# A change to a kernel

A Trainium2 kernel in raw Bass. Each change is traced through the code before it is run; then its result is given, and at the end why.

## The inputs

The reference program's inputs, by name, type and shape:

~~~text
L0_attn_hidden_states: float32 [8, 512, 512]
L0_attn_Wq: float32 [512, 2048]
L0_attn_Wk: float32 [512, 512]
L0_attn_Wv: float32 [512, 512]
L0_attn_Wo: float32 [2048, 512]
L0_ffn_router_w: float32 [32, 512]
L0_ffn_e_bias: float32 [32]
L0_ffn_W_gate: float32 [32, 512, 256]
L0_ffn_W_up: float32 [32, 512, 256]
L0_ffn_W_down: float32 [32, 256, 512]
L0_ffn_shared_gate: float32 [512, 512]
L0_ffn_shared_up: float32 [512, 512]
L0_ffn_shared_down: float32 [512, 512]
~~~

## The kernel

This version passes the check below. Parts that the changes do not touch are left out, as marked.

~~~python
from contextlib import ExitStack
import concourse.bass as bass
import numpy as np
from concourse import mybir
P = 128
F32 = mybir.dt.float32
BF16 = mybir.dt.bfloat16
FP16 = mybir.dt.float16
I32 = mybir.dt.int32
U32 = mybir.dt.uint32
ALU = mybir.AluOpType
ACT = mybir.ActivationFunctionType
AX_X = mybir.AxisListType.X
DM = 512
DC = DM // P
# ... lines 16 to 18 left out
DH = 128
HALF = DH // 2
SEQ = 512
NT = SEQ // P
# ... lines 23 to 29 left out
THREE = ((0, 0), (0, 1), (1, 0))
X_SCALE = 2.0 ** 10
W_SCALE = 2.0 ** 10
O_SCALE = 2.0 ** 8
def attention_phase(nc, x, w_q, w_k, w_v, w_o, consts, x2, acc, rows):
    B = x.shape[0]
    QK = (G + 1) * DH
    with ExitStack() as ctx:
        def sb(name, shape, dt=F32):
            return ctx.enter_context(nc.sbuf_tensor(name, shape, dt))
        def sem(name):
            return ctx.enter_context(nc.semaphore(name))
        wq = [sb(f"wq_{n}", [P, DC, HEADS * DH], FP16) for n in ("high", "low")]
        wkv = [sb(f"wkv_{n}", [P, DC, KV, 2 * DH], FP16) for n in ("high", "low")]
        wo = [sb(f"wo_{n}", [P, HEADS, DM], FP16) for n in ("high", "low")]
# ... lines 45 to 57 left out
        o_t = [sb(f"o_t_{n}", [P, G, SEQ], FP16) for n in ("high", "low")]
        x_in = sb("x_in", [P, NT, DM])
        x_acc = sb("x_acc", [P, NT, DM])
        x_t = [sb(f"x_t_{n}", [P, DC, SEQ], FP16) for n in ("high", "low")]
# ... lines 62 to 83 left out
        bn = sb("bn", [P, NT, 6])
# ... lines 85 to 89 left out
        tr_ps = [ctx.enter_context(nc.psum_tensor(f"tr_ps{n}", [P, 512], F32)) for n in range(2)]
# ... lines 91 to 95 left out
        w_high = sem("w_high")
        w_low = sem("w_low")
        masks_cast = sem("masks_cast")
        x_loaded = sem("x_loaded")
# ... lines 100 to 102 left out
        stats_step = sem("stats_step")
# ... lines 104 to 432 left out
        def _(dve):
# ... lines 434 to 466 left out
            def x_low(b, i, bank):
                dve.wait_ge(x_high_ready, NT * b + i + 1)
                nc.vector.scalar_tensor_tensor(out=x_t[1][:, :, i * P:(i + 1) * P],
                                               in0=bank[:].rearrange("p (c t) -> p c t", c=DC), scalar=X_SCALE,
                                               in1=x_t[0][:, :, i * P:(i + 1) * P], op0=ALU.mult,
                                               op1=ALU.subtract).then_inc(x_t_ready, 1)
# ... lines 473 to 561 left out
            def residual(c, b, g, tiles, bank=None):
                for i in tiles:
                    dve.wait_ge(projected, NT * c + PROJECTION.index(i) + 1)
                    if g:
                        dve.wait_ge(x2_added[i % 2], NT // 2 * c)
                    else:
                        dve.wait_ge(acc_loaded, 16 * (b + 1))
                    nc.vector.scalar_tensor_tensor(out=x_acc[:, i, :], in0=(bank or score_ps[i % 2])[:],
                                                   scalar=0.5 / (O_SCALE * W_SCALE), in1=x_acc[:, i, :], op0=ALU.mult,
                                                   op1=ALU.add).then_inc(x2_added[i % 2], 1)
# ... lines 572 to 637 left out
        def _(pe):
# ... lines 639 to 776 left out
            def unit(c, b, g, prepare, more):
# ... lines 778 to 780 left out
                held = c is not None and g > 0
# ... lines 782 to 843 left out
E_ = 32
GROUPS = 8
TOP_GROUPS = 3
K = 4
FF = 256
FC = FF // P
SH = 512
SC = SH // P
# ... lines 852 to 857 left out
def slot_tiles(cap):
    n = -(-cap // P)
    assert cap % n == 0
    return n, cap // n
AT_TOKEN = DM
# ... lines 863 to 877 stand in the diff
        return self.room[:, n, 0, :].rearrange("p (c i) -> p c i", c=DC)
    def up(self, n):
        return self.room[:, n, 1, :].rearrange("p (c i) -> p c i", c=DC)
    def down(self, n):
        return self.room[:, n, 2, :].rearrange("p (c d) -> p c d", c=FC)
# ... lines 883 to 894 stand in the diff
    cap = capacity(T)
    GE = E_ // GROUPS
    RING = 3
    PICK_STEPS = 19
    PLACE_STEPS = 9
    with ExitStack() as ctx:
        def sb(name, shape, dt=F32):
            return ctx.enter_context(nc.sbuf_tensor("r_" + name, shape, dt))
        def sem(name):
            return ctx.enter_context(nc.semaphore("r_" + name))
        ident = held.ident
        before = sb("before", [P, P])
# ... lines 907 to 912 left out
        which = sb("which", [P, E_])
# ... lines 914 to 928 stand in the diff
        rstd = sb("rstd", [P, NT])
# ... lines 930 to 957 left out
        tr_ps = [ctx.enter_context(nc.psum_tensor(f"r_tr_ps{n}", [P, 512], F32)) for n in range(2)]
        gate_ps = [ctx.enter_context(nc.psum_tensor(f"r_gate_ps{n}", [P, 512], F32)) for n in range(2)]
        up_ps = [ctx.enter_context(nc.psum_tensor(f"r_up_ps{n}", [P, 512], F32)) for n in range(2)]
        down_ps = gate_ps
# ... lines 962 to 967 left out
        shared_loaded = sem("shared_loaded")
# ... lines 969 to 975 stand in the diff
        h_step = sem("h_step")
        h_high_ready = sem("h_high_ready")
        h_low_ready = sem("h_low_ready")
        down_done = sem("down_done")
        summed = sem("summed")
        base_stored = sem("base_stored")
        stats_step = sem("stats_step")
        root_step = sem("root_step")
        newton_step = sem("newton_step")
        yn_ready = sem("yn_ready")
        yn_turned = sem("yn_turned")
        y_t_ready = sem("y_t_ready")
        y_high_ready = sem("y_high_ready")
# ... lines 989 to 998 left out
        token_copied = sem("token_copied")
# ... lines 1000 to 1010 stand in the diff
            for to, w in zip(raw, (shared_gate, shared_up, shared_down)):
                sp.dma_start(to, w.rearrange("(r p) n -> p r n", p=P)).then_inc(shared_loaded, 16)
            sp.dma_start(rw[:], router_w).then_inc(loaded, 16)
            sp.dma_start(bias[:], e_bias.partition_broadcast(P)).then_inc(loaded, 16)
            sp.dma_start(first[:], consts["first"].partition_broadcast(P)).then_inc(loaded, 16)
            sp.dma_start(which[:], consts["which"].partition_broadcast(P)).then_inc(loaded, 16)
# ... lines 1017 to 1045 stand in the diff
                    pool.wait_ge(down_done, NT * b)
                pool.wait_ge(h_high_ready, SC * b + f + 1)
                nc.gpsimd.tensor_tensor(h_part[1][:, f, :], h[:, f, :], h_part[0][:, f, :], ALU.subtract).then_inc(h_low_ready, 1)
            def copy_tokens(b):
                if b >= RING:
                    pool.wait_ge(scattered, ONE_SCATTER * (b - RING + 1))
                nc.gpsimd.tensor_copy(yn[b % RING][:, :, AT_TOKEN:AT_TOKEN + 1],
                                      token[:, b * NT:(b + 1) * NT].unsqueeze(2)).then_inc(token_copied, 1)
            def scatter(b, some):
                pool.wait_ge(rest_cleared, RING)
                pool.wait_ge(token_copied, b + 1)
                pool.wait_ge(yn_ready, NT * (b + 1))
                pool.wait_ge(slots_ready, b + 1)
                for n in some:
                    i, k = n // K, n % K
                    pool.indirect_dma_start(rows_dram, bass.IndirectOffsetOnAxis(ap=sk_i[:, i, k:k + 1], axis=0),
                                            yn[b % RING][:, i, :], None, bounds_check=E_ * cap - 1,
                                            oob_is_err=False).then_inc(scattered, 16)
            for n in range(RING):
                nc.gpsimd.memset(yn[n][:, :, AT_SLOTS + K:ROW], 0.0).then_inc(rest_cleared, 1)
            y_low(0)
            for b in range(B):
# ... lines 1068 to 1081 stand in the diff
            act.preload_act_table_set("natural_log_exp_and_others")
            def root(b):
                act.wait_ge(stats_step, (2 * NT + 1) * (b + 1))
                nc.scalar.activation(rstd[:], vpe[:], ACT.Ln).then_inc(root_step, 1)
                act.wait_ge(root_step, 2 * b + 1)
# ... lines 1087 to 1098 stand in the diff
                    for q in range(4):
                        m = 4 * n + q
                        act.wait_ge(w_turned, m + 1)
                        nc.scalar.activation(turned_w[n][0][:, :, q * P:(q + 1) * P], gate_ps[m % 2][:].rearrange("p (c t) -> p c t", c=4),
                                             ACT.Copy, scale=W_SCALE).then_inc(w_high_ready, 1)
# ... lines 1104 to 1107 left out
            def features(b):
                for i in range(NT):
                    act.wait_ge(yn_turned, NT * b + i + 1)
                    if b:
                        act.wait_ge(logits_done, b)
# ... lines 1113 to 1121 stand in the diff
                if m >= 2:
                    act.wait_ge(h_step, 2 * (m - 1))
                nc.scalar.activation(sig[:, f % 2, :], gate_ps[f % 2][:], ACT.Sigmoid, scale=1.0 / (X_SCALE * W_SCALE)).then_inc(sig_ready, 1)
            def h_high(b, f):
                act.wait_ge(h_step, 2 * (SC * b + f + 1))
                if b:
                    act.wait_ge(down_done, NT * b)
                nc.scalar.copy(h_part[0][:, f, :], h[:, f, :]).then_inc(h_high_ready, 1)
# ... lines 1130 to 1136 left out
            nc.scalar.copy(rw_t[:], tr_ps[0][:, 0:DC * E_].rearrange("p (c e) -> p c e", e=E_)).then_inc(rw_ready, 1)
            norm(0)
            weights_high()
            features(0)
# ... lines 1141 to 1165 stand in the diff
            pe.wait_ge(cast, 3)
            for d in range(DC):
                ins = nc.tensor.transpose(tr_ps[0][:, d * E_:(d + 1) * E_], rw[:, d * P:(d + 1) * P], ident[0:E_, 0:E_])
# ... lines 1169 to 1179 left out
            def turn(b):
                for i in range(NT):
                    pe.wait_ge(yn_ready, NT * b + i + 1)
                    if NT * b + i >= 2:
                        pe.wait_ge(y_high_ready, NT * b + i - 1)
                    for d in range(DC):
                        ins = nc.tensor.transpose(tr_ps[i % 2][:, d * P:(d + 1) * P], yn[b % RING][:, i, d * P:(d + 1) * P], ident[:])
                    ins.then_inc(yn_turned, 1)
# ... lines 1188 to 1206 left out
            def gate_up(b, f):
                m = SC * b + f
                if f < 2:
                    if b:
                        pe.wait_ge(summed, NT * b - 1 + f)
                        pe.wait_ge(h_step, 2 * SC * b)
                else:
                    pe.wait_ge(h_step, 2 * (m - 1))
                pe.wait_ge(y_low_ready, NT * (b + 1))
# ... lines 1216 to 1222 stand in the diff
                for f in chunks:
                    for n, (h_, w_) in enumerate(THREE):
                        ins = nc.tensor.matmul(down_ps[i % 2][:], h_part[h_][:, f, i * P:(i + 1) * P], sd[w_][:, f, :],
                                               start=(f == 0 and n == 0), stop=(f == SC - 1 and n == 2))
                if chunks[-1] == SC - 1:
                    ins.then_inc(down_done, 1)
# ... lines 1229 to 1265 stand in the diff
                for i in range(NT):
                    nc.vector.bn_aggr(mv[:, i, :], bn[:, i, :]).then_inc(stats_step, 1)
                dve.wait_ge(stats_step, base + 2 * NT)
                nc.vector.tensor_scalar(vpe[:], mv[:, :, 1], EPS, None, ALU.add).then_inc(stats_step, 1)
# ... lines 1270 to 1373 left out
            def silu_product(b, f):
                m = SC * b + f
                dve.wait_ge(sig_ready, m + 1)
                nc.vector.tensor_tensor(sig[:, f % 2, :], sig[:, f % 2, :], gate_ps[f % 2][:], ALU.mult).then_inc(h_step, 1)
                dve.wait_ge(h_step, 2 * m + 1)
                dve.wait_ge(up_done, m + 1)
                if b:
# ... lines 1381 to 1393 stand in the diff
            nc.vector.memset(ones_b[:], 1.0).then_inc(cast, 1)
            nc.vector.memset(seen[:], 0.0).then_inc(cast, 1)
# ... lines 1396 to 1410 left out
            best_groups(0)
# ... lines 1412 to 1418 stand in the diff
                    picks(0)
# ... lines 1420 to 1426 stand in the diff
                    placing(0)
                    slots(0)
# ... lines 1429 to 1442 stand in the diff
    XS = 4
    w_gate, w_up, w_down = w
    out_rows = out.rearrange("b t d -> (b t) d")
    with ExitStack() as ctx:
        def sb(name, shape, dt=F32):
            return ctx.enter_context(nc.sbuf_tensor("e_" + name, shape, dt))
        def sem(name):
            return ctx.enter_context(nc.semaphore("e_" + name))
        def sems(name, n):
            return [sem(f"{name}{i}") for i in range(n)]
        def banks(name):
            return [ctx.enter_context(nc.psum_tensor(f"e_{name}{n}", [P, 512], F32)) for n in range(2)]
# ... lines 1455 to 1459 left out
        yo = [sb(f"yo{n}", [ct, n_ct, DM]) for n in range(XS)]
        wg_part, wu_part, wd_part = ([[sb(f"{name}{n}_{part}", shape, FP16) for part in ("high", "low")] for n in range(2)]
                                     for name, shape in (("wg", [P, DC, FF]), ("wu", [P, DC, FF]), ("wd", [P, FC, DM])))
        xp_t = [[sb(f"xp_t{n}_{part}", [P, DC, cap], FP16) for part in ("high", "low")] for n in range(2)]
# ... lines 1464 to 1470 stand in the diff
        w_high = sem("w_high")
        w_low = sem("w_low")
        x_high_ready = sem("x_high_ready")
        h_high_ready = sem("h_high_ready")
        h_low_ready = sem("h_low_ready")
        mine_step = sem("mine_step")
        share_ready = sem("share_ready")
        added = sem("added")
        copied_out = sem("copied_out")
        turned = sem("turned")
        xp_ready = sem("xp_ready")
        gate_done = sem("gate_done")
        up_done = sem("up_done")
        sig_ready = sem("sig_ready")
# ... lines 1485 to 1491 stand in the diff
                          acc_dram[part].rearrange("(p r) d -> p (r d)", p=P)).then_inc(copied_out, 16)
        block = ctx.enter_context(nc.Block())
        @block.sync
        def _(sp):
            def load_x(e):
                if e >= XS:
                    sp.wait_ge(turned, n_ct * (e - XS + 1))
                    sp.wait_ge(share_ready, e - XS + 1)
# ... lines 1500 to 1511 stand in the diff
        def _(pool):
            def weigh(e):
                n = e % XS
                pool.wait_ge(x_loaded[n], 16 * (e // XS + 1))
# ... lines 1516 to 1525 left out
                nc.gpsimd.tensor_tensor(mine[n][:, :, 0:2], mine[n][:, :, 0:2], mine[n][:, :, 2:4], ALU.add).then_inc(mine_step, 1)
# ... lines 1527 to 1529 left out
            def add(e):
                n = e % XS
# ... lines 1532 to 1547 stand in the diff
            act.preload_act_table_set("sigmoid_and_others")
            def up_high(e):
                act.wait_ge(held.up_loaded[e % SETS], 32 * (e // SETS + 1))
                if e >= 2:
                    act.wait_ge(up_done, e - 1)
                for whole, part in ((held.gate(e % SETS), wg_part), (held.up(e % SETS), wu_part)):
                    nc.scalar.activation(part[e % 2][0][:], whole, ACT.Copy, scale=W_SCALE).then_inc(w_high, 1)
            def down_high(e):
                act.wait_ge(held.down_loaded[e % SETS], 16 * (e // SETS + 1))
                if e >= 2:
                    act.wait_ge(down_done, n_ct * (e - 1))
                nc.scalar.activation(wd_part[e % 2][0][:], held.down(e % SETS), ACT.Copy, scale=W_SCALE).then_inc(w_high, 1)
            def copy_turned(e):
                for j in range(n_ct):
                    act.wait_ge(turned, n_ct * e + j + 1)
                    nc.scalar.activation(xp_t[e % 2][0][:, :, j * ct:(j + 1) * ct],
                                         tr_ps[j % 2][:, 0:DC * ct].rearrange("p (c t) -> p c t", c=DC),
                                         ACT.Copy, scale=X_SCALE).then_inc(x_high_ready, 1)
            def copy_down(e):
                act.wait_ge(share_ready, e + 1)
                if e >= XS:
                    act.wait_ge(added, ONE_ADD * (e - XS + 1))
                for j in range(n_ct):
# ... lines 1571 to 1594 stand in the diff
        def _(dve):
            def low(part, whole, scale):
                return nc.vector.scalar_tensor_tensor(out=part[1], in0=whole, scalar=scale, in1=part[0], op0=ALU.mult,
                                                      op1=ALU.subtract)
            def up_low(e):
# ... lines 1600 to 1630 stand in the diff
        def _(pe):
            def turn(e):
                n = e % XS
                pe.wait_ge(x_loaded[n], 16 * (e // XS + 1))
                for j in range(n_ct):
                    if n_ct * e + j >= 2:
                        pe.wait_ge(xp_ready, n_ct * e + j - 1)
                    for d in range(DC):
                        ins = nc.tensor.transpose(tr_ps[j % 2][:, d * ct:(d + 1) * ct], xg[n][:, j, 0:DM].rearrange("p (q c) -> p c q", c=DC)[:, d, :],
                                                  ident[0:ct, 0:ct])
# ... lines 1641 to 1660 stand in the diff
                    for f in range(FC):
                        for m, (h_, w_) in enumerate(THREE):
                            ins = nc.tensor.matmul(down_ps[j % 2][0:ct, :], h_part[e % 2][h_][:, f, j * ct:(j + 1) * ct],
# ... lines 1664 to 1671 stand in the diff
                if e:
                    down(e - 1)
            down(E_ - 1)
# ... lines 1675 to 1685 left out
def host_constants2(T):
    cap = capacity(T)
# ... lines 1688 to 1703 left out
def block_kernel(nc, a, consts, out):
    x = a["L0_attn_hidden_states"]
    B = x.shape[0]
    T = B * SEQ
# ... lines 1708 to 1722 stand in the diff
        "L0_ffn_shared_down"]
def kernel(**inputs):
# ... lines 1725 to 1727 left out
    arrays, ins, consts = {}, {}, {}
    for name in _INS:
        a = np.ascontiguousarray(inputs[name])
        arrays[f"in_{name}_dram"] = a
        ins[name] = nc.dram_tensor(f"in_{name}_dram", a.shape, mybir.dt.from_np(a.dtype), kind="ExternalInput").ap()
    shape = inputs["L0_attn_hidden_states"].shape
    for name, a in host_constants2(shape[0] * shape[1]).items():
        arrays[f"const_{name}_dram"] = a
        consts[name] = nc.dram_tensor(f"const_{name}_dram", a.shape, mybir.dt.from_np(a.dtype), kind="ExternalInput").ap()
# ... lines 1737 to 1740 left out
~~~

## The check

Each version is built for the chip and then run in the instruction-level simulator with its race detector on. The run must end, and the outputs must be finite and agree with the reference within bounds. A version can fail by a data race, a semaphore race, a deadlock, NaN or inf, wrong values, a read of memory that it has not written, or a refusal by the build. The simulator fills memory that was never written with NaN and refuses most reads of bytes that still belong to an earlier tile. The race detector takes semaphore waits and drains, with what follows from them, as order. Queue order serves between TensorE's matmuls and transposes, except in the row-tile case below; on another engine it does not order a compute instruction's write after an earlier compute instruction's read, whatever the distance. It also counts as data races, when nothing orders them, two engines on one PSUM bank and 32-partition quadrant, reads included; two matmuls from different row tiles of one tiling mode into one bank and quadrant; and two Pool instructions in which different Q7 cores both read or both write the same 16 partitions, the cores being counted from each operand's start partition. A wait on an engine's compute instruction covers its earlier compute instructions. Most reads of SBUF or PSUM bytes last written under another tensor's name are refused, padding included.

## Change 1, to the kernel above

~~~diff
--- before.py
+++ after.py
@@ -863,15 +863,21 @@
 AT_WEIGHTS = DM + 1
 AT_SLOTS = AT_WEIGHTS + K
 ROW = DM + 16
-SETS = 5
+SETS = 4
+EARLY = 5
+PIECES = 2 * 4
+Y_RING = 5
 class Held:
-    def __init__(self, nc, ctx, cap):
+    def __init__(self, nc, ctx, cap, tokens):
         n_ct, ct = slot_tiles(cap)
         def sb(name, shape, dt=F32):
             return ctx.enter_context(nc.sbuf_tensor("held_" + name, shape, dt))
         self.room = sb("expert_w", [P, SETS, 3, DC * FF])
         self.ident = sb("ident", [P, P])
         self.own = sb("own", [ct, n_ct, E_])
+        self.token_i = sb("token_i", [P, tokens // P], I32)
+        self.shared_w = [[sb(f"w_t{n}_{part}", [P, 4, DM], FP16) for part in ("high", "low")] for n in range(3)]
+        self.y_part = [[sb(f"y{n}_{part}", [P, DC, SEQ], FP16) for part in ("high", "low")] for n in range(Y_RING)]
         self.up_loaded = [ctx.enter_context(nc.semaphore(f"expert_up_loaded{n}")) for n in range(SETS)]
         self.down_loaded = [ctx.enter_context(nc.semaphore(f"expert_down_loaded{n}")) for n in range(SETS)]
     def gate(self, n):
@@ -883,12 +889,14 @@
     def tail_room(self, n):
         flat = self.room[:, SETS - 2:SETS, :, :].rearrange("p n m w -> p (n m w)")
         return flat[:, n * 4 * DM:(n + 1) * 4 * DM].rearrange("p (r d) -> p r d", d=DM)
-def load_expert(eng, held, w_gate, w_up, w_down, e):
+def load_up(eng, held, w_gate, w_up, e):
     n = e % SETS
     eng.dma_start(held.gate(n), w_gate[e].rearrange("(p c) i -> p c i", p=P)).then_inc(held.up_loaded[n], 16)
     eng.dma_start(held.up(n), w_up[e].rearrange("(p c) i -> p c i", p=P)).then_inc(held.up_loaded[n], 16)
+def load_down(eng, held, w_down, e):
+    n = e % SETS
     eng.dma_start(held.down(n), w_down[e].rearrange("(p c) d -> p c d", p=P)).then_inc(held.down_loaded[n], 16)
-def routing_phase(nc, x2, router_w, e_bias, shared_gate, shared_up, shared_down, consts, acc_dram, rows_dram, held,
+def routing_phase(nc, x2, router_w, e_bias, shared_gate, shared_up, shared_down, consts, rows_dram, held,
                   w_gate, w_up, w_down):
     B = x2.shape[0]
     T = B * SEQ
@@ -914,15 +922,16 @@
         lower = sb("lower", [P, GROUPS, GROUPS])
         token = sb("token", [P, T // P])
         raw = [held.tail_room(n) for n in range(3)]
-        turned_w = [[sb(f"w_t{n}_{part}", [P, 4, DM], FP16) for part in ("high", "low")] for n in range(3)]
+        turned_w = held.shared_w
         sg, su, sd = turned_w
-        xr = [sb(f"xr{n}", [P, NT, DM]) for n in range(RING)]
+        xr = [sb(f"xr{n}", [P, NT, DM]) for n in range(2)]
         yn = [sb(f"yn{n}", [P, NT, ROW]) for n in range(RING)]
         sig = sb("sig", [P, 2, SEQ])
         h = sb("h", [P, SC, SEQ])
         h_part = [sb(f"h_{part}", [P, SC, SEQ], FP16) for part in ("high", "low")]
         y_t = sb("y_t", [P, DC, SEQ])
-        y_part = [[sb(f"y{n}_{part}", [P, DC, SEQ], FP16) for part in ("high", "low")] for n in range(2)]
+        y_part = held.y_part
+        x_sum = sb("x_sum", [P, NT, DM])
         bn = sb("bn", [P, NT, 6])
         mv = sb("mv", [P, NT, 2])
         vpe = sb("vpe", [P, NT])
@@ -969,7 +978,8 @@
         w_turned = sem("w_turned")
         w_high_ready = sem("w_high_ready")
         w_ready = sem("w_ready")
-        x_loaded = [sem(f"x_loaded{n}") for n in range(RING)]
+        x_loaded = [sem(f"x_loaded{n}") for n in range(2)]
+        x_sum_loaded = sem("x_sum_loaded")
         gate_done = sem("gate_done")
         up_done = sem("up_done")
         sig_ready = sem("sig_ready")
@@ -1000,11 +1010,16 @@
         scattered = sem("scattered")
         ALL_LOADS = 16 * 9
         ONE_SCATTER = 16 * NT * K
+        IN_STAGE = EARLY * PIECES // B
+        assert IN_STAGE * B == EARLY * PIECES and IN_STAGE >= 5
+        def place(b, n):
+            q = IN_STAGE * b + n
+            return q // PIECES, q % PIECES
         block = ctx.enter_context(nc.Block())
         @block.sync
         def _(sp):
             def load_x(b):
-                sp.dma_start(xr[b % RING][:], x2[b].rearrange("(i p) d -> p i d", p=P)).then_inc(x_loaded[b % RING], 16)
+                sp.dma_start(xr[b % 2][:], x2[b].rearrange("(i p) d -> p i d", p=P)).then_inc(x_loaded[b % 2], 16)
             load_x(0)
             for to, name in ((ident, "ident"), (before, "before")):
                 sp.dma_start(to[:], consts[name]).then_inc(loaded, 16)
@@ -1017,29 +1032,43 @@
             sp.dma_start(lower[:], consts["lower"].partition_broadcast(P)).then_inc(loaded, 16)
             sp.dma_start(token[:], consts["token"]).then_inc(loaded, 16)
             sp.dma_start(held.own[:], consts["own"]).then_inc(loaded, 16)
-            for b in range(1, min(RING, B)):
-                load_x(b)
+            if B > 1:
+                load_x(1)
+            def load_sum(q):
+                if q:
+                    sp.wait_ge(base_stored, 16 * q)
+                sp.dma_start(x_sum[:], x2[q].rearrange("(i p) d -> p i d", p=P)).then_inc(x_sum_loaded, 16)
+            def store_sum(q):
+                sp.wait_ge(summed, NT * (q + 1))
+                sp.dma_start(x2[q].rearrange("(i p) d -> p i d", p=P), x_sum[:]).then_inc(base_stored, 16)
+            load_sum(0)
             for b in range(B):
+                if b + 2 < B:
+                    sp.wait_ge(yn_ready, NT * (b + 1))
+                    load_x(b + 2)
                 if b == max(B - 3, 0):
                     sp.wait_ge(w_ready, 12)
                     for e in range(SETS):
-                        load_expert(sp, held, w_gate, w_up, w_down, e)
-                sp.wait_ge(summed, NT * (b + 1))
-                sp.dma_start(acc_dram[b * SEQ:(b + 1) * SEQ, :].rearrange("(i p) d -> p i d", p=P), xr[b % RING][:]).then_inc(base_stored, 16)
-                if b + RING < B:
-                    sp.wait_ge(base_stored, 16 * (b + 1))
-                    load_x(b + RING)
-            sp.wait_ge(base_stored, 16 * B)
+                        load_up(sp, held, w_gate, w_up, e)
+                        load_down(sp, held, w_down, e)
+                for n in range(IN_STAGE):
+                    q, part = place(b, n)
+                    if part == PIECES - 1:
+                        store_sum(q)
+                        if q + 1 < EARLY:
+                            load_sum(q + 1)
+            sp.wait_ge(base_stored, 16 * EARLY)
         @block.gpsimd
         def _(pool):
             pool.wait_ge(loaded, ALL_LOADS)
+            nc.gpsimd.tensor_copy(held.token_i[:], token[:])
             def y_low(b):
                 for i in range(NT):
                     t = slice(i * P, (i + 1) * P)
-                    if b >= 2:
-                        pool.wait_ge(up_done, SC * (b - 1))
+                    if b >= Y_RING:
+                        pool.wait_ge(up_done, SC * (b - Y_RING + 1))
                     pool.wait_ge(y_high_ready, NT * b + i + 1)
-                    nc.gpsimd.tensor_tensor(y_part[b % 2][1][:, :, t], y_t[:, :, t], y_part[b % 2][0][:, :, t],
+                    nc.gpsimd.tensor_tensor(y_part[b % Y_RING][1][:, :, t], y_t[:, :, t], y_part[b % Y_RING][0][:, :, t],
                                             ALU.subtract).then_inc(y_low_ready, 1)
             def h_low(b, f):
                 if b:
@@ -1068,14 +1097,11 @@
                 if b < B - 1:
                     y_low(b + 1)
                 copy_tokens(b)
-                h_low(b, 0)
-                scatter(b, range(0, 3))
-                h_low(b, 1)
-                scatter(b, range(3, 9))
-                h_low(b, 2)
-                scatter(b, range(9, 10))
-                h_low(b, 3)
-                scatter(b, range(10, NT * K))
+                for n, some in enumerate((range(0, 3), range(3, 8), range(8, 10), range(10, 12), range(12, NT * K))):
+                    q, part = place(b, n)
+                    if part < SC:
+                        h_low(q, part)
+                    scatter(b, some)
             pool.wait_ge(scattered, ONE_SCATTER * B)
         @block.scalar
         def _(act):
@@ -1087,12 +1113,12 @@
                 nc.scalar.activation(rstd[:], rstd[:], ACT.Exp, scale=-0.5).then_inc(root_step, 1)
             def norm(b):
                 act.wait_ge(newton_step, 9 * (b + 1))
-                act.wait_ge(x_loaded[b % RING], 16 * (b // RING + 1))
+                act.wait_ge(x_loaded[b % 2], 16 * (b // 2 + 1))
                 if b >= RING:
                     act.wait_ge(scattered, ONE_SCATTER * (b - RING + 1))
                     act.wait_ge(yn_turned, NT * (b - RING + 1))
                 for i in range(NT):
-                    nc.scalar.activation(yn[b % RING][:, i, 0:DM], xr[b % RING][:, i, :], ACT.Identity,
+                    nc.scalar.activation(yn[b % RING][:, i, 0:DM], xr[b % 2][:, i, :], ACT.Identity,
                                          scale=rstd[:, i:i + 1], bias=shift[:, i:i + 1]).then_inc(yn_ready, 1)
             def weights_high():
                 for n in range(3):
@@ -1113,9 +1139,9 @@
                         act.wait_ge(y_low_ready, NT * b)
                     turned = tr_ps[i % 2][:].rearrange("p (c t) -> p c t", c=DC)
                     nc.scalar.activation(y_t[:, :, i * P:(i + 1) * P], turned, ACT.Copy, scale=X_SCALE).then_inc(y_t_ready, 1)
-                    if b >= 2:
-                        act.wait_ge(up_done, SC * (b - 1))
-                    nc.scalar.activation(y_part[b % 2][0][:, :, i * P:(i + 1) * P], turned, ACT.Copy, scale=X_SCALE).then_inc(y_high_ready, 1)
+                    if b >= Y_RING:
+                        act.wait_ge(up_done, SC * (b - Y_RING + 1))
+                    nc.scalar.activation(y_part[b % Y_RING][0][:, :, i * P:(i + 1) * P], turned, ACT.Copy, scale=X_SCALE).then_inc(y_high_ready, 1)
             def gate_sigmoid(b, f):
                 m = SC * b + f
                 act.wait_ge(gate_done, m + 1)
@@ -1141,25 +1167,32 @@
             router(0)
             if B > 1:
                 norm(1)
+            def sigmoid_of(b, n):
+                q, part = place(b, n)
+                if part < SC:
+                    gate_sigmoid(q, part)
+            def high_of(b, n):
+                q, part = place(b, n)
+                if part < SC:
+                    h_high(q, part)
             for b in range(B):
-                gate_sigmoid(b, 0)
+                sigmoid_of(b, 0)
                 if b + 1 < B:
                     features(b + 1)
-                h_high(b, 0)
-                gate_sigmoid(b, 1)
+                high_of(b, 0)
+                sigmoid_of(b, 1)
                 if b + 2 < B:
                     act.preload_act_table_set("natural_log_exp_and_others")
                     root(b + 2)
                     act.preload_act_table_set("sigmoid_and_others")
-                h_high(b, 1)
+                high_of(b, 1)
                 if b + 1 < B:
                     router(b + 1)
                 if b + 2 < B:
                     norm(b + 2)
-                gate_sigmoid(b, 2)
-                h_high(b, 2)
-                gate_sigmoid(b, 3)
-                h_high(b, 3)
+                for n in range(2, IN_STAGE):
+                    sigmoid_of(b, n)
+                    high_of(b, n)
         @block.tensor
         def _(pe):
             pe.wait_ge(loaded, ALL_LOADS)
@@ -1216,7 +1249,7 @@
                 for w, ps, done in ((sg, gate_ps, gate_done), (su, up_ps, up_done)):
                     for d in range(DC):
                         for n, (y_, w_) in enumerate(THREE):
-                            ins = nc.tensor.matmul(ps[f % 2][:], w[w_][:, d, f * P:(f + 1) * P], y_part[b % 2][y_][:, d, :],
+                            ins = nc.tensor.matmul(ps[f % 2][:], w[w_][:, d, f * P:(f + 1) * P], y_part[b % Y_RING][y_][:, d, :],
                                                    start=(d == 0 and n == 0), stop=(d == DC - 1 and n == 2))
                     ins.then_inc(done, 1)
             def down(b, i, chunks):
@@ -1229,37 +1262,36 @@
             turn(0)
             logits(0)
             pe.wait_ge(w_ready, 12)
+            def piece(b, n):
+                q, part = place(b, n)
+                if part < SC:
+                    gate_up(q, part)
+                else:
+                    i = part - SC
+                    pe.wait_ge(h_low_ready, SC * (q + 1))
+                    if i >= 2:
+                        pe.wait_ge(summed, NT * q + i - 1)
+                    down(q, i, range(SC))
             for b in range(B):
-                gate_up(b, 0)
+                piece(b, 0)
                 if b + 1 < B:
                     turn(b + 1)
                 if b:
                     places(b)
-                gate_up(b, 1)
+                piece(b, 1)
                 if not b:
                     places(b)
                 if b + 1 < B:
                     logits(b + 1)
-                gate_up(b, 2)
-                gate_up(b, 3)
-                pe.wait_ge(h_low_ready, SC * b + 3)
-                pe.wait_ge(h_step, 2 * (SC * b + 2) + 1)
-                down(b, 0, (0, 1, 2))
-                pe.wait_ge(h_step, 2 * (SC * b + 3) + 1)
-                down(b, 1, (0, 1, 2))
-                pe.wait_ge(h_low_ready, SC * (b + 1))
-                down(b, 0, (3,))
-                down(b, 1, (3,))
-                for i in (2, 3):
-                    pe.wait_ge(summed, NT * b + i - 1)
-                    down(b, i, (0, 1, 2, 3))
+                for n in range(2, IN_STAGE):
+                    piece(b, n)
         @block.vector
         def _(dve):
             def statistics(b):
                 base = (2 * NT + 1) * b
-                dve.wait_ge(x_loaded[b % RING], 16 * (b // RING + 1))
+                dve.wait_ge(x_loaded[b % 2], 16 * (b // 2 + 1))
                 for i in range(NT):
-                    nc.vector.bn_stats(bn[:, i, :], xr[b % RING][:, i, :]).then_inc(stats_step, 1)
+                    nc.vector.bn_stats(bn[:, i, :], xr[b % 2][:, i, :]).then_inc(stats_step, 1)
                 dve.wait_ge(stats_step, base + NT)
                 if b:
                     dve.wait_ge(newton_step, 9 * b)
@@ -1381,13 +1413,18 @@
                     dve.wait_ge(h_low_ready, SC * b)
                 nc.vector.scalar_tensor_tensor(out=h[:, f, :], in0=sig[:, f % 2, :], scalar=O_SCALE / (X_SCALE * W_SCALE) ** 2,
                                                in1=up_ps[f % 2][:], op0=ALU.mult, op1=ALU.mult).then_inc(h_step, 1)
-            def residual(b, i):
+            def residual(q, i):
                 if i == 0:
-                    dve.wait_ge(x_loaded[b % RING], 16 * (b // RING + 1))
-                    dve.wait_ge(yn_ready, NT * (b + 1))
-                dve.wait_ge(down_done, NT * b + i + 1)
-                nc.vector.scalar_tensor_tensor(out=xr[b % RING][:, i, :], in0=down_ps[i % 2][:], scalar=1.0 / (O_SCALE * W_SCALE),
-                                               in1=xr[b % RING][:, i, :], op0=ALU.mult, op1=ALU.add).then_inc(summed, 1)
+                    dve.wait_ge(x_sum_loaded, 16 * (q + 1))
+                dve.wait_ge(down_done, NT * q + i + 1)
+                nc.vector.scalar_tensor_tensor(out=x_sum[:, i, :], in0=down_ps[i % 2][:], scalar=1.0 / (O_SCALE * W_SCALE),
+                                               in1=x_sum[:, i, :], op0=ALU.mult, op1=ALU.add).then_inc(summed, 1)
+            def piece(b, n):
+                q, part = place(b, n)
+                if part < SC:
+                    silu_product(q, part)
+                else:
+                    residual(q, part - SC)
             statistics(0)
             dve.wait_ge(loaded, ALL_LOADS)
             nc.vector.tensor_copy(before_b[:], before[:]).then_inc(cast, 1)
@@ -1412,7 +1449,7 @@
             for b in range(B):
                 if b:
                     placing(b)
-                silu_product(b, 0)
+                piece(b, 0)
                 if b:
                     slots(b)
                 else:
@@ -1420,7 +1457,7 @@
                     count_picks(0)
                 if b + 2 < B:
                     statistics(b + 2)
-                silu_product(b, 1)
+                piece(b, 1)
                 if b + 2 < B:
                     refine(b + 2)
                 if not b:
@@ -1429,14 +1466,14 @@
                 if b + 1 < B:
                     group_scores(b + 1)
                     best_groups(b + 1)
-                silu_product(b, 2)
+                piece(b, 2)
                 if b + 1 < B:
                     picks(b + 1)
-                silu_product(b, 3)
+                piece(b, 3)
                 if b + 1 < B:
                     count_picks(b + 1)
-                for i in range(NT):
-                    residual(b, i)
+                for n in range(4, IN_STAGE):
+                    piece(b, n)
 def expert_phase(nc, T, w, rows_dram, acc_dram, out, held):
     cap = capacity(T)
     n_ct, ct = slot_tiles(cap)
@@ -1464,7 +1501,14 @@
         sig = [sb(f"sig{n}", [P, FC, cap]) for n in range(2)]
         h = [sb(f"h{n}", [P, FC, cap]) for n in range(2)]
         h_part = [[sb(f"h{n}_{part}", [P, FC, cap], FP16) for part in ("high", "low")] for n in range(2)]
-        tr_ps, gate_ps, up_ps, down_ps = banks("tr_ps"), banks("gate_ps"), banks("up_ps"), banks("down_ps")
+        tr_ps, down_ps = banks("tr_ps"), banks("down_ps")
+        gate_ps, up_ps, wide_ps, wider_ps = (ctx.enter_context(nc.psum_tensor(f"e_{name}", [P, 512], F32))
+                                            for name in ("gate_ps", "up_ps", "wide_ps", "wider_ps"))
+        s_sig = sb("s_sig", [P, SEQ])
+        s_h = sb("s_h", [P, SEQ])
+        s_part = [sb(f"s_{part}", [P, SC, SEQ], FP16) for part in ("high", "low")]
+        s_out = sb("s_out", [P, NT, DM])
+        sg, su, sd = held.shared_w
         def by_chunk(bank):
             return bank[:, 0:FC * cap].rearrange("p (c t) -> p c t", c=FC)
         x_loaded = sems("x_loaded", XS)
@@ -1485,7 +1529,27 @@
         h_step = sem("h_step")
         down_done = sem("down_done")
         yo_ready = sem("yo_ready")
+        s_gate_done = sem("s_gate_done")
+        s_up_done = sem("s_up_done")
+        s_sig_ready = sem("s_sig_ready")
+        s_step = sem("s_step")
+        s_high_ready = sem("s_high_ready")
+        s_low_ready = sem("s_low_ready")
+        s_down_done = sem("s_down_done")
+        s_out_ready = sem("s_out_ready")
+        s_added = sem("s_added")
         ONE_ADD = 16 * n_ct
+        LATE = (T // SEQ - EARLY) * PIECES
+        ONE_SEQUENCE = 16 * NT
+        assert LATE * 4 == E_ * 3
+        def late_pieces(e):
+            return [(n // PIECES, n % PIECES) for n in range(3 * (e + 1) // 4, 3 * (e + 2) // 4) if n < LATE]
+        def late_adds(e):
+            return sum(part == PIECES - 1 for o in range(e + 1) for _, part in late_pieces(o))
+        def up_count(e):
+            return 3 * e + 1 if e else 2
+        def down_count(e):
+            return min(3 * e + 5, 3 * E_)
         def copy_half(eng, n):
             part = slice(n * T // 2, (n + 1) * T // 2)
             eng.dma_start(out_rows[part].rearrange("(p r) d -> p (r d)", p=P),
@@ -1500,12 +1564,18 @@
                 sp.dma_start(xg[e % XS][:], rows_dram[e * cap:(e + 1) * cap, :].rearrange("(j p) d -> p j d", p=ct)).then_inc(x_loaded[e % XS], 16)
             for e in range(XS):
                 load_x(e)
+            def load_weights(e):
+                sp.wait_ge(w_low, up_count(e - SETS))
+                load_up(sp, held, w_gate, w_up, e)
+                sp.wait_ge(w_low, down_count(e - SETS))
+                load_down(sp, held, w_down, e)
+            load_weights(SETS)
             for e in range(XS, E_):
-                if e + 1 >= SETS and e + 1 < E_:
-                    sp.wait_ge(w_low, 3 * (e + 1 - SETS + 1))
-                    load_expert(sp, held, w_gate, w_up, w_down, e + 1)
+                if SETS < e + 1 < E_:
+                    load_weights(e + 1)
                 load_x(e)
             sp.wait_ge(added, ONE_ADD * E_)
+            sp.wait_ge(s_added, ONE_SEQUENCE * late_adds(E_ - 1))
             copy_half(sp, 0)
             sp.wait_ge(copied_out, 32)
         @block.gpsimd
@@ -1532,16 +1602,39 @@
                 pool.wait_ge(share_ready, e + 1)
                 if e:
                     pool.wait_ge(added, ONE_ADD * e)
+                    if late_adds(e):
+                        pool.wait_ge(s_added, ONE_SEQUENCE * late_adds(e))
                 pool.wait_ge(yo_ready, n_ct * (e + 1))
                 for j in range(n_ct):
                     pool.indirect_dma_start(acc_dram, bass.IndirectOffsetOnAxis(ap=goal[n][:, j:j + 1], axis=0), yo[n][:, j, :], None,
                                             bounds_check=T + cap - 1, oob_is_err=True, compute_op=ALU.add).then_inc(added, 16)
+            def s_low(q, f):
+                m = SC * q + f
+                pool.wait_ge(s_high_ready, m + 1)
+                if q:
+                    pool.wait_ge(s_down_done, NT * q)
+                nc.gpsimd.tensor_tensor(s_part[1][:, f, :], s_h[:], s_part[0][:, f, :], ALU.subtract).then_inc(s_low_ready, 1)
+            def s_add(q, experts):
+                pool.wait_ge(added, ONE_ADD * experts)
+                pool.wait_ge(s_out_ready, NT * (q + 1))
+                for i in range(NT):
+                    n = NT * (EARLY + q) + i
+                    pool.indirect_dma_start(acc_dram, bass.IndirectOffsetOnAxis(ap=held.token_i[:, n:n + 1], axis=0), s_out[:, i, :], None,
+                                            bounds_check=T + cap - 1, oob_is_err=True, compute_op=ALU.add).then_inc(s_added, 16)
             for e in range(2):
                 weigh(e)
             for e in range(E_):
-                if e + 2 < E_:
-                    weigh(e + 2)
-                add(e)
+                for q, part in late_pieces(e):
+                    if part < SC:
+                        s_low(q, part)
+                if e:
+                    if e + 1 < E_:
+                        weigh(e + 1)
+                    add(e - 1)
+                for q, part in late_pieces(e):
+                    if part == PIECES - 1:
+                        s_add(q, e)
+            add(E_ - 1)
             pool.wait_ge(added, ONE_ADD * E_)
         @block.scalar
         def _(act):
@@ -1571,24 +1664,46 @@
                     act.wait_ge(down_done, n_ct * e + j + 1)
                     nc.scalar.activation(yo[e % XS][:, j, :], down_ps[j % 2][0:ct, :], ACT.Copy,
                                          scale=share[e % XS][:, j:j + 1]).then_inc(yo_ready, 1)
+            def s_piece(q, part):
+                if part < SC:
+                    m = SC * q + part
+                    act.wait_ge(s_gate_done, m + 1)
+                    if m:
+                        act.wait_ge(s_step, 2 * m)
+                    nc.scalar.activation(s_sig[:], wide_ps[:], ACT.Sigmoid, scale=1.0 / (X_SCALE * W_SCALE)).then_inc(s_sig_ready, 1)
+                    act.wait_ge(s_step, 2 * (m + 1))
+                    if q:
+                        act.wait_ge(s_down_done, NT * q)
+                    nc.scalar.copy(s_part[0][:, part, :], s_h[:]).then_inc(s_high_ready, 1)
+                else:
+                    i = part - SC
+                    act.wait_ge(s_down_done, NT * q + i + 1)
+                    if q:
+                        act.wait_ge(s_added, ONE_SEQUENCE * q)
+                    nc.scalar.activation(s_out[:, i, :], (wide_ps, wider_ps)[i % 2][:], ACT.Copy,
+                                         scale=1.0 / (O_SCALE * W_SCALE)).then_inc(s_out_ready, 1)
             up_high(0)
             copy_turned(0)
             for e in range(E_):
-                down_high(e)
                 if e + 1 < E_:
                     up_high(e + 1)
-                    copy_turned(e + 1)
+                for q, part in late_pieces(e):
+                    s_piece(q, part)
                 act.wait_ge(gate_done, e + 1)
                 if e >= 2:
                     act.wait_ge(h_step, 2 * (e - 1))
-                nc.scalar.activation(sig[e % 2][:], by_chunk(gate_ps[e % 2]), ACT.Sigmoid,
+                nc.scalar.activation(sig[e % 2][:], by_chunk(gate_ps), ACT.Sigmoid,
                                      scale=1.0 / (X_SCALE * W_SCALE)).then_inc(sig_ready, 1)
+                down_high(e)
+                if e + 1 < E_:
+                    copy_turned(e + 1)
+                act.wait_ge(h_step, 2 * (e + 1))
+                nc.scalar.copy(h_part[e % 2][0][:], h[e % 2][:]).then_inc(h_high_ready, 1)
                 if e:
                     copy_down(e - 1)
-                act.wait_ge(h_step, 2 * (e + 1))
-                nc.scalar.copy(h_part[e % 2][0][:], h[e % 2][:]).then_inc(h_high_ready, 1)
             copy_down(E_ - 1)
             act.wait_ge(added, ONE_ADD * E_)
+            act.wait_ge(s_added, ONE_SEQUENCE * late_adds(E_ - 1))
             copy_half(act, 1)
             act.wait_ge(copied_out, 32)
         @block.vector
@@ -1600,31 +1715,45 @@
                 if e >= 2:
                     dve.wait_ge(up_done, e - 1)
                 for m, (whole, part) in enumerate(((held.gate(e % SETS), wg_part), (held.up(e % SETS), wu_part))):
-                    dve.wait_ge(w_high, 3 * e + m + 1)
+                    dve.wait_ge(w_high, up_count(e) - 1 + m)
                     low([t[:] for t in part[e % 2]], whole, W_SCALE).then_inc(w_low, 1)
             def down_low(e):
                 if e >= 2:
                     dve.wait_ge(down_done, n_ct * (e - 1))
-                dve.wait_ge(w_high, 3 * e + 3)
+                dve.wait_ge(w_high, down_count(e))
                 low([t[:] for t in wd_part[e % 2]], held.down(e % SETS), W_SCALE).then_inc(w_low, 1)
             def x_low(e):
                 for j in range(n_ct):
                     dve.wait_ge(x_high_ready, n_ct * e + j + 1)
                     low([t[:, :, j * ct:(j + 1) * ct] for t in xp_t[e % 2]],
                         tr_ps[j % 2][:, 0:DC * ct].rearrange("p (c t) -> p c t", c=DC), X_SCALE).then_inc(xp_ready, 1)
+            def s_product(q, f):
+                m = SC * q + f
+                dve.wait_ge(s_sig_ready, m + 1)
+                nc.vector.tensor_tensor(s_sig[:], s_sig[:], wide_ps[:], ALU.mult).then_inc(s_step, 1)
+                dve.wait_ge(s_step, 2 * m + 1)
+                dve.wait_ge(s_up_done, m + 1)
+                if m:
+                    dve.wait_ge(s_low_ready, m)
+                nc.vector.scalar_tensor_tensor(out=s_h[:], in0=s_sig[:], scalar=O_SCALE / (X_SCALE * W_SCALE) ** 2,
+                                               in1=wider_ps[:], op0=ALU.mult, op1=ALU.mult).then_inc(s_step, 1)
             up_low(0)
             x_low(0)
             for e in range(E_):
-                down_low(e)
                 if e + 1 < E_:
                     up_low(e + 1)
-                    x_low(e + 1)
+                for q, part in late_pieces(e):
+                    if part < SC:
+                        s_product(q, part)
                 dve.wait_ge(sig_ready, e + 1)
-                nc.vector.tensor_tensor(sig[e % 2][:], sig[e % 2][:], by_chunk(gate_ps[e % 2]), ALU.mult).then_inc(h_step, 1)
+                nc.vector.tensor_tensor(sig[e % 2][:], sig[e % 2][:], by_chunk(gate_ps), ALU.mult).then_inc(h_step, 1)
                 dve.wait_ge(h_step, 2 * e + 1)
                 dve.wait_ge(up_done, e + 1)
                 nc.vector.scalar_tensor_tensor(out=h[e % 2][:], in0=sig[e % 2][:], scalar=H_SCALE / (X_SCALE * W_SCALE) ** 2,
-                                               in1=by_chunk(up_ps[e % 2]), op0=ALU.mult, op1=ALU.mult).then_inc(h_step, 1)
+                                               in1=by_chunk(up_ps), op0=ALU.mult, op1=ALU.mult).then_inc(h_step, 1)
+                down_low(e)
+                if e + 1 < E_:
+                    x_low(e + 1)
                 dve.wait_ge(h_high_ready, e + 1)
                 nc.vector.tensor_tensor(h_part[e % 2][1][:], h[e % 2][:], h_part[e % 2][0][:], ALU.subtract).then_inc(h_low_ready, 1)
         @block.tensor
@@ -1641,20 +1770,20 @@
                     ins.then_inc(turned, 1)
             def gate_up(e):
                 pe.wait_ge(xp_ready, n_ct * (e + 1))
-                pe.wait_ge(w_low, 3 * e + 2)
-                if e >= 2:
-                    pe.wait_ge(h_step, 2 * (e - 1))
+                pe.wait_ge(w_low, up_count(e))
+                if e:
+                    pe.wait_ge(h_step, 2 * e)
                 for w_part, ps, done in ((wg_part, gate_ps, gate_done), (wu_part, up_ps, up_done)):
                     for f in range(FC):
                         for d in range(DC):
                             for m, (x_, w_) in enumerate(THREE):
-                                ins = nc.tensor.matmul(ps[e % 2][:, f * cap:(f + 1) * cap], w_part[e % 2][w_][:, d, :].rearrange("p (q f) -> p f q", f=FC)[:, f, :],
+                                ins = nc.tensor.matmul(ps[:, f * cap:(f + 1) * cap], w_part[e % 2][w_][:, d, :].rearrange("p (q f) -> p f q", f=FC)[:, f, :],
                                                        xp_t[e % 2][x_][:, d, :], start=(d == 0 and m == 0),
                                                        stop=(d == DC - 1 and m == 2))
                     ins.then_inc(done, 1)
             def down(e):
                 pe.wait_ge(h_low_ready, e + 1)
-                pe.wait_ge(w_low, 3 * e + 3)
+                pe.wait_ge(w_low, down_count(e))
                 for j in range(n_ct):
                     if n_ct * e + j >= 2:
                         pe.wait_ge(yo_ready, n_ct * e + j - 1)
@@ -1664,8 +1793,39 @@
                                                    wd_part[e % 2][w_][:, f, :], start=(f == 0 and m == 0),
                                                    stop=(f == FC - 1 and m == 2))
                     ins.then_inc(down_done, 1)
-            turn(0)
+            def s_gate_up(q, f):
+                m = SC * q + f
+                if m:
+                    pe.wait_ge(s_step, 2 * m)
+                if q and f < 2:
+                    pe.wait_ge(s_out_ready, NT * q - 1 + f)
+                y = held.y_part[(EARLY + q) % Y_RING]
+                for w_part, ps, done in ((sg, wide_ps, s_gate_done), (su, wider_ps, s_up_done)):
+                    for d in range(DC):
+                        for n, (y_, w_) in enumerate(THREE):
+                            ins = nc.tensor.matmul(ps[:], w_part[w_][:, d, f * P:(f + 1) * P], y[y_][:, d, :],
+                                                   start=(d == 0 and n == 0), stop=(d == DC - 1 and n == 2))
+                    ins.then_inc(done, 1)
+            def s_down(q, i):
+                pe.wait_ge(s_low_ready, SC * (q + 1))
+                pe.wait_ge(s_step, 2 * SC * (q + 1))
+                if i >= 2:
+                    pe.wait_ge(s_out_ready, NT * q + i - 1)
+                for f in range(SC):
+                    for n, (h_, w_) in enumerate(THREE):
+                        ins = nc.tensor.matmul((wide_ps, wider_ps)[i % 2][:], s_part[h_][:, f, i * P:(i + 1) * P], sd[w_][:, f, :],
+                                               start=(f == 0 and n == 0), stop=(f == SC - 1 and n == 2))
+                ins.then_inc(s_down_done, 1)
+            def s_piece(q, part):
+                if part < SC:
+                    s_gate_up(q, part)
+                else:
+                    s_down(q, part - SC)
             for e in range(E_):
+                for q, part in late_pieces(e):
+                    s_piece(q, part)
+                if not e:
+                    turn(0)
                 gate_up(e)
                 if e + 1 < E_:
                     turn(e + 1)
@@ -1708,15 +1868,15 @@
     cap = capacity(T)
     def scratch(name, shape, dt=F32):
         return nc.dram_tensor(name, shape, dt, kind="Internal").ap()
-    x2 = scratch("x2", [B, SEQ, DM])
-    acc = scratch("acc", [B * SEQ + cap, DM])
+    acc = scratch("acc", [T + cap, DM])
+    x2 = acc[0:T, :].rearrange("(b t) d -> b t d", b=B)
     rows = scratch("rows", [E_ * cap, ROW])
     attention_phase(nc, x, a["L0_attn_Wq"], a["L0_attn_Wk"], a["L0_attn_Wv"], a["L0_attn_Wo"], consts, x2, acc, rows)
     with ExitStack() as ctx:
-        held = Held(nc, ctx, cap)
+        held = Held(nc, ctx, cap, T)
         w = [a[f"L0_ffn_W_{name}"] for name in ("gate", "up", "down")]
         routing_phase(nc, x2, a["L0_ffn_router_w"], a["L0_ffn_e_bias"], a["L0_ffn_shared_gate"], a["L0_ffn_shared_up"],
-                      a["L0_ffn_shared_down"], consts, acc, rows, held, *w)
+                      a["L0_ffn_shared_down"], consts, rows, held, *w)
         expert_phase(nc, T, w, rows, acc, out, held)
 _INS = ["L0_attn_hidden_states", "L0_attn_Wq", "L0_attn_Wk", "L0_attn_Wv", "L0_attn_Wo", "L0_ffn_router_w",
         "L0_ffn_e_bias", "L0_ffn_W_gate", "L0_ffn_W_up", "L0_ffn_W_down", "L0_ffn_shared_gate", "L0_ffn_shared_up",
~~~

### Trace

1. The hunks in order.
- Held: `SETS` 5→4, and new `EARLY` 5, `PIECES` 8, `Y_RING` 5. It gains `token_i`, `shared_w` and `y_part` (5 pairs), and `load_expert` is split into up and down.
- Routing buffers: `xr` has 2 slots, and `x_sum` and `x_sum_loaded` are new.
- Routing sync: `load_x` runs two ahead, `load_sum`/`store_sum` work on x2 in place, and experts are loaded at stage B-3.
- Routing pool, scalar, tensor, vector: work on the shared expert runs by `place(b, n)`, IN_STAGE pieces per stage.
- Expert PSUM: gate and up get one bank each; the freed banks become `wide_ps` and `wider_ps`. New `s_*` buffers and semaphores appear.
- Expert engines: late pieces of the shared expert are woven in, down conversions are moved, and `up_count`/`down_count` are new.
- Block: `x2` becomes a view of `acc[0:T]`.

2. Sizes. `assert LATE * 4 == E_ * 3` needs LATE = 24, hence B = 8 and T = 4096. `IN_STAGE` = 5·8/8 = 5, and 5·8 = 40, so both asserts hold at B = 8. Sequences 0–4 are early and 5–7 late. PSUM in the expert phase is tr 2, down 2, gate, up, wide, wider: 8 banks.

3. SBUF. Per partition, held has room 48 KiB, `shared_w` 24 KiB and `y_part` 40 KiB. The expert phase adds 20 KiB of `s_*`. The capacity function and several buffers are left out, so the total cannot be formed. `tail_room` with 4 sets spans sets 2 and 3: 6144 floats, exactly 3·4·512.

4. Does `xr` with two slots get overwritten early? `load_x(b + 2)` follows `sp.wait_ge(yn_ready, NT * (b + 1))`. The norm of b waits newton steps, which follow the statistics of b, so both readers are finished. The residual no longer reads `xr`.

5. `x_sum`: `load_sum(q)` waits `base_stored` 16q, the residual waits `x_sum_loaded` 16(q+1), and the store waits `summed` 4(q+1). The store into x2[q] comes after `load_x(q)` landed, through norm, turn, gate and down. The in-place DRAM update is ordered.

6. `y_part` ring: sequence 5 takes slot 0 behind `up_done` ≥ 4, sequence 7 slot 2 behind 12. Pieces 0–3 and 16–19 precede stages 4 and 6, so the waits can be met. Slots 0, 1, 2 then hold sequences 5, 6, 7, which is `(EARLY + q) % Y_RING`.

7. Routing PE banks. Removed waits were on `h_step` before the first downs. Now `pe.wait_ge(h_low_ready, SC * (q + 1))` follows `h_high` and both products of all four chunks, so gate banks 0 and 1 are free. For `gate_up(q, 0)` the wait `summed` ≥ 4q-1 frees bank 0 from down 2, and f = 1 waits 4q for bank 1. Here f selects `gate_ps[f % 2]`, and up uses other banks, so that formula suffices.

8. Routing liveness. Stage 4 begins with part 4 of sequence 2 and needs `h_low` of piece 19, issued in stage 3 before scatter(3, 12..15). Slots(3) come in DVE stage 3. No circle appears. At stage 7, part 4 falls on n = 1, after places(7), which DVE needs for piece 0; that also closes.

9. Expert weight counts. ACT makes up 0 (2), up 1 (4), down 0 (5), up 2 (7), down 1 (8). `up_count(1)` = 4, `down_count(0)` = 5, `down_count(1)` = 8; the last is min(98, 96) = 96. DVE runs in the same order. `load_weights(4)` waits `w_low` 2 and 5, both reachable from the first sets.

10. `late_pieces`: e = 0 gives piece 0, e = 1 piece 1, e = 2 piece 2, e = 3 none, e = 9 piece 7, e = 10 piece 8, e = 30 piece 23, e = 31 none. All 24 appear once.

11. First expert trip: PE does `s_gate_up(0, 0)`, then turn(0). ACT does up_high(0), copy_turned(0), up_high(1), then the sigmoid into `s_sig`. DVE's up_low(1) has its `w_high` 3 and 4 before the sigmoid. Nothing circles.

12. Bank reuse within one late sequence: m ≥ 1 waits `s_step` 2m, so DVE has read both `wide_ps` and `wider_ps`. `s_down` waits `s_step` 2·SC·(q+1), and i = 2, 3 wait `s_out_ready` 4q+1, 4q+2, freeing the bank of i-2.

13. Is the next sequence's first gate/up safe? The wait is `if q and f < 2: pe.wait_ge(s_out_ready, NT * q - 1 + f)`. For q = 1, f = 0 the value is 3: outputs 0, 1, 2 are copied, output 3 not necessarily. Output 3 lies in `(wide_ps, wider_ps)[3 % 2]`, that is `wider_ps`. Yet unlike the routing form, `s_gate_up` at every f writes both banks: `((sg, wide_ps, s_gate_done), (su, wider_ps, s_up_done))`. The wait of 4 comes only at f = 1, too late.

14. Does another wait order ACT's read of output 3 before these up matmuls? ACT reads it in iteration e = 9, after up_high(10). Between `s_down(0, 3)` and `s_gate_up(1, 0)` PE waits as follows.
- gate_up(9): xp_ready of expert 9, `w_low` 28, `h_step` 18, all produced from iteration 8 or before.
- turn(10): x_loaded of expert 10 (its SP load hangs on experts 6 and 7) and xp_ready of expert 9.
- down(8): `h_low_ready` 9, `w_low` 29, and `yo_ready` reaching at most copy_down(7) or the first tile of expert 8, which PE itself must precede.
- s_gate_up(1, 0): `s_step` 8, `s_out_ready` 3.

None follows ACT's read in iteration 9. The copy also waits nothing that PE's later work supplies, so no reverse order exists either.

15. The pair is thus TensorE writing and ScalarE reading the same bank and all quadrants, unordered. The Trainium skill's PSUM page says such pairs collide rather than stall, and that the guard must be by bank and quadrant. The same happens at q = 2: wait 7 against output 7.

16. Remaining places: `s_add` alternates with `add` through `added` and `s_added`, so accumulating DMAs do not overlap. `s_out` reuse waits `s_added`. `token_i` is written by Pool in the earlier block, before the expert block reads it.

17. Weighing: the space total stays open, and no routing fault was found. The missing order on `wider_ps` between sequences is on every schedule for a detector that works from waits. The forecast is a data race on that bank near expert 10.

Verdict before the run: it fails with a data race (chance of passing: 5 in 100).

### Result

The version failed with a data race.

~~~text
PsumBankConflict: PSUM bank conflict (core 0): PE WRITE(e_wider_ps) and the earlier Activation READ(e_wider_ps) both use PSUM bank 7, partitions 0-31, and nothing orders them: the earlier instruction is Activation instruction #3272 and engine PE is only synchronized with Activation instructions through #3269.
Prior Instruction I-42276 : ACT Activation wait:S[e_s_down_done]>=4 out=[dt.float32@e_s_out_set+1536:[[2048, 128], [1, 512]]] in=[dt.float32@e_wider_ps_set:[[512, 128], [1, 512]], 0, 0.000003814697265625, 0] func=ActivationFunctionType.Copy  update:S[e_s_out_ready]++1
Current Instruction I-44473 :  PE Matmult out=[dt.float32@e_wider_ps_set:[[512, 128], [1, 512]]] in=[dt.float16@held_y1_high_set:[[2048, 128], [1, 512]], dt.float16@held_w_t1_high_set:[[2048, 128], [1, 128]]] start_tensor_calc=True stop_tensor_calc=False tile_size=(128, 128) tile_position=(0, 0) 
~~~

## Trying a fix

Step 13 found this fault, and step 14 ruled out any other order. The message shows it at `NT * q - 1 + f` = 3: the ACT read I-42276, waiting `s_down_done` >= 4, is #3272, PE is synchronized through #3269, and PE write I-44473 hits `e_wider_ps`, bank 7.

~~~diff
--- before.py
+++ after.py
@@ -1798,6 +1798,6 @@
                 if m:
                     pe.wait_ge(s_step, 2 * m)
-                if q and f < 2:
-                    pe.wait_ge(s_out_ready, NT * q - 1 + f)
+                if q and not f:
+                    pe.wait_ge(s_out_ready, NT * q)
                 y = held.y_part[(EARLY + q) % Y_RING]
                 for w_part, ps, done in ((sg, wide_ps, s_gate_done), (su, wider_ps, s_up_done)):
~~~

At `f` = 0 PE now waits for 4 or 8 outputs, so ScalarE has finished with both banks; later `f` follow in queue order. Outputs 3 and 7 are copied in ScalarE iterations 9 and 20, before PE's pieces 8 and 16 in iterations 10 and 21, and those copies need only earlier PE work, so no circle forms. The SBUF total already built. The remaining risk is a later race, or wrong values in sequences 6 and 7, that the first stop hid. Chance of passing: 90 in 100.

The patched version passed the check.

The run confirms the order on `wider_ps` and that no second fault was hidden; the patched version was not run on a chip. The patch cures the fault and gives up an overlap: the `sg` matmuls into `wide_ps` need only output 2, yet now wait for output 3 as well. "need only earlier PE work" is false: for q = 1 the copies also wait `s_added` from Pool, which closes no circle.

## Why change 1 failed

Two engines on one PSUM bank and quadrant need a semaphore order. This follows from the Trainium skill's PSUM page and the message; the page says the chip raises `PSUM_COLLISION` and returns wrong data when they overlap. Before the change the expert phase had no shared-expert matmuls on these banks, and the routing `gate_up` kept up on banks of its own. A whole iteration of PE work lies between, so overlap on a chip may be rare; not run.

The trace in hindsight. The forecast of the trace was right, by the right cause. Steps 13 and 14 decided it: value 3 against a fourth copy, and both banks written at f = 0.

Step 14 has one false clause, `yo_ready` reaching "the first tile of expert 8". A bank holds `FC * cap` within 512 floats, so cap is at most 256 and n_ct at most 2; the value waited for is at most n_ct·8, the end of copy_down(7). Had the clause been true, copy_down(8) follows the read on ACT and would have closed the race.

Step 8's claim that DVE needs places(7) for piece 0 is wrong; the printed `silu_product` has no such wait.

The first version was built and ran as far as the race, which already settled step 3's open space total. The patched version's pass settles the liveness for the simulator.

To carry over. When a wait formula is copied to code that assigns PSUM banks differently, list every bank that the matmuls between this wait and the next one write, and check that the count, or another order, covers the last reader of each.
